# Attention operand stack: interleaved row order of the split Q/K copies, reshaped load DMAs, and an earlier place for the loads in the plan

A Trainium2 kernel in raw Bass, reviewed for correctness before it was run.

## The reference

~~~python
import numpy as np
import jax
import jax.numpy as jnp
def _softmax(x, axis=-1):
    return jax.nn.softmax(x, axis=axis)
def _gelu(x):
    return jax.nn.gelu(x, approximate=True)
def _silu(x):
    return jax.nn.silu(x)
def _sigmoid(x):
    return jax.nn.sigmoid(x)
def _layernorm(x, axis=-1, eps=1e-05):
    m = jnp.mean(x, axis=axis, keepdims=True)
    v = jnp.var(x, axis=axis, keepdims=True)
    return (x - m) / jnp.sqrt(v + eps)
def _scatter_add(tgt, idx, src, axis=0):
    return tgt.at[idx].add(src)
def _segment_sum(src, seg, n):
    return jax.ops.segment_sum(src, seg, n)
kernel_name = 'mk_seq_preln_d1_jaxref_r4_bb7288'
def setup_inputs(seed: int=0):
    np.random.seed(seed)
    _w = jnp.asarray
    def _L0_attn_setup():
        import jax, jax.numpy as jnp
        import numpy as np
        import math
        IN_DIM = 256
        LATENT_DIM = 64
        OUT_DIM = 256
        def _kaiming(key, fan_out, fan_in):
            std = math.sqrt(2.0 / fan_in)
            return jax.random.normal(key, (fan_out, fan_in), dtype=jnp.float32) * std
        key = jax.random.key(seed)
        kx, kt, kp, kg = jax.random.split(key, 4)
        x = jax.random.normal(kx, (8, 1024, IN_DIM), dtype=jnp.float32)
        W_theta = _kaiming(kt, LATENT_DIM, IN_DIM)
        W_phi = _kaiming(kp, LATENT_DIM, IN_DIM)
        W_g = _kaiming(kg, OUT_DIM, IN_DIM)
        return {'x': x, 'W_theta': W_theta, 'W_phi': W_phi, 'W_g': W_g}
    _L0_attn_in = _L0_attn_setup()
    def _L0_ffn_setup():
        import jax, jax.numpy as jnp
        import numpy as np
        HID = 256
        NH = 16
        NKV = 4
        HD = HID // NH
        E = 8
        TOPK = 2
        FFN = 512
        EPS = 1e-05
        THETA = 10000.0
        def _rmsnorm(x, w):
            var = jnp.mean(x * x, axis=-1, keepdims=True)
            return x * jax.lax.rsqrt(var + EPS) * w
        def _rope_tables(S):
            inv_freq = 1.0 / THETA ** (jnp.arange(0, HD, 2, dtype=jnp.float32) / HD)
            freqs = jnp.arange(S, dtype=jnp.float32)[:, None] * inv_freq[None, :]
            emb = jnp.concatenate([freqs, freqs], axis=-1)
            return (jnp.cos(emb), jnp.sin(emb))
        def _apply_rope(t, cos, sin):
            t1, t2 = jnp.split(t, 2, axis=-1)
            rot = jnp.concatenate([-t2, t1], axis=-1)
            return t * cos[None, :, None, :] + rot * sin[None, :, None, :]
        key = jax.random.key(seed)
        ks = jax.random.split(key, 6)
        B, S = (1, 512)
        x = jax.random.normal(ks[0], (B, S, HID), dtype=jnp.float32)
        wqkv = jax.random.normal(ks[1], ((NH + 2 * NKV) * HD, HID), dtype=jnp.float32) * 0.02
        wo = jax.random.normal(ks[2], (HID, NH * HD), dtype=jnp.float32) * 0.02
        gate_w = jax.random.normal(ks[3], (E, HID), dtype=jnp.float32) * 0.02
        w13 = jax.random.normal(ks[4], (E, 2 * FFN, HID), dtype=jnp.float32) * 0.02
        w2 = jax.random.normal(ks[5], (E, HID, FFN), dtype=jnp.float32) * 0.02
        return {'x': x, 'ln1_w': jnp.ones((HID,), jnp.float32), 'ln2_w': jnp.ones((HID,), jnp.float32), 'wqkv': wqkv, 'wo': wo, 'gate_w': gate_w, 'w13': w13, 'w2': w2}
    _L0_ffn_in = _L0_ffn_setup()
    _d = {'L0_attn_x': _L0_attn_in['x'], 'L0_attn_W_theta': _L0_attn_in['W_theta'], 'L0_attn_W_phi': _L0_attn_in['W_phi'], 'L0_attn_W_g': _L0_attn_in['W_g'], 'L0_ffn_ln1_w': _L0_ffn_in['ln1_w'], 'L0_ffn_ln2_w': _L0_ffn_in['ln2_w'], 'L0_ffn_wqkv': _L0_ffn_in['wqkv'], 'L0_ffn_wo': _L0_ffn_in['wo'], 'L0_ffn_gate_w': _L0_ffn_in['gate_w'], 'L0_ffn_w13': _L0_ffn_in['w13'], 'L0_ffn_w2': _L0_ffn_in['w2']}
    _x0 = _d['L0_attn_x']
    _d['L0_attn_x'] = jax.random.normal(jax.random.fold_in(jax.random.key(seed), 1), (4, 1024, 256), dtype=_x0.dtype)
    del _x0
    return _d
def reference(L0_attn_x, L0_attn_W_theta, L0_attn_W_phi, L0_attn_W_g, L0_ffn_ln1_w, L0_ffn_ln2_w, L0_ffn_wqkv, L0_ffn_wo, L0_ffn_gate_w, L0_ffn_w13, L0_ffn_w2):
    def _L0_attn_ref(x, W_theta, W_phi, W_g):
        import jax, jax.numpy as jnp
        import numpy as np
        import math
        IN_DIM = 256
        LATENT_DIM = 64
        OUT_DIM = 256
        def _kaiming(key, fan_out, fan_in):
            std = math.sqrt(2.0 / fan_in)
            return jax.random.normal(key, (fan_out, fan_in), dtype=jnp.float32) * std
        theta_x = jnp.einsum('bnf,lf->bnl', x, W_theta)
        phi_x = jnp.einsum('bnf,lf->bnl', x, W_phi)
        fun_g_x = jnp.einsum('bnf,of->bno', x, W_g)
        scale = 1.0 / math.sqrt(IN_DIM)
        att = jnp.einsum('bnl,bml->bnm', theta_x, phi_x) * scale
        return jnp.einsum('bnm,bmo->bno', att, fun_g_x)
    def _L0_ffn_ref(x, ln1_w, ln2_w, wqkv, wo, gate_w, w13, w2):
        import jax, jax.numpy as jnp
        import numpy as np
        HID = 256
        NH = 16
        NKV = 4
        HD = HID // NH
        E = 8
        TOPK = 2
        FFN = 512
        EPS = 1e-05
        THETA = 10000.0
        def _rmsnorm(x, w):
            var = jnp.mean(x * x, axis=-1, keepdims=True)
            return x * jax.lax.rsqrt(var + EPS) * w
        def _rope_tables(S):
            inv_freq = 1.0 / THETA ** (jnp.arange(0, HD, 2, dtype=jnp.float32) / HD)
            freqs = jnp.arange(S, dtype=jnp.float32)[:, None] * inv_freq[None, :]
            emb = jnp.concatenate([freqs, freqs], axis=-1)
            return (jnp.cos(emb), jnp.sin(emb))
        def _apply_rope(t, cos, sin):
            t1, t2 = jnp.split(t, 2, axis=-1)
            rot = jnp.concatenate([-t2, t1], axis=-1)
            return t * cos[None, :, None, :] + rot * sin[None, :, None, :]
        B, S, _ = x.shape
        h = _rmsnorm(x, ln1_w)
        qkv = jnp.einsum('bsh,oh->bso', h, wqkv)
        q = qkv[..., :NH * HD].reshape(B, S, NH, HD)
        k = qkv[..., NH * HD:(NH + NKV) * HD].reshape(B, S, NKV, HD)
        v = qkv[..., (NH + NKV) * HD:].reshape(B, S, NKV, HD)
        cos, sin = _rope_tables(S)
        q = _apply_rope(q, cos, sin)
        k = _apply_rope(k, cos, sin)
        groups = NH // NKV
        k = jnp.repeat(k, groups, axis=2)
        v = jnp.repeat(v, groups, axis=2)
        scale = HD ** (-0.5)
        scores = jnp.einsum('bqhd,bkhd->bhqk', q, k) * scale
        causal = jnp.tril(jnp.ones((S, S), dtype=bool))
        scores = jnp.where(causal[None, None], scores, jnp.finfo(scores.dtype).min)
        probs = jax.nn.softmax(scores, axis=-1)
        attn = jnp.einsum('bhqk,bkhd->bqhd', probs, v).reshape(B, S, NH * HD)
        x = x + jnp.einsum('bso,ho->bsh', attn, wo)
        h = _rmsnorm(x, ln2_w).reshape(-1, HID)
        T = h.shape[0]
        logits = jnp.einsum('th,eh->te', h, gate_w)
        rprobs = jax.nn.softmax(logits.astype(jnp.float32), axis=-1)
        topw, topi = jax.lax.top_k(rprobs, TOPK)
        topw = topw / jnp.sum(topw, axis=-1, keepdims=True)
        wfull = jnp.zeros((T, E), jnp.float32).at[jnp.arange(T)[:, None], topi].set(topw)
        wfull = wfull.astype(h.dtype)
        out = jnp.zeros((T, HID), h.dtype)
        for e in range(E):
            w1 = w13[e, :FFN]
            w3 = w13[e, FFN:]
            g = jax.nn.silu(h @ w1.T) * (h @ w3.T)
            out = out + jnp.einsum('tf,hf->th', g, w2[e]) * wfull[:, e:e + 1]
        return x + out.reshape(B, S, HID)
    x = L0_attn_x
    x = x + _L0_attn_ref(_layernorm(x, axis=-1), L0_attn_W_theta, L0_attn_W_phi, L0_attn_W_g)
    x = x + _L0_ffn_ref(_layernorm(x, axis=-1), L0_ffn_ln1_w, L0_ffn_ln2_w, L0_ffn_wqkv, L0_ffn_wo, L0_ffn_gate_w, L0_ffn_w13, L0_ffn_w2)
    return x
_drawn_inputs = setup_inputs
def setup_inputs(seed=0):
    import zlib
    import numpy as np
    out = dict(_drawn_inputs(seed))
    spreads = {'L0_ffn_ln1_w': (1.0, 0.6), 'L0_ffn_ln2_w': (1.0, 0.6)}
    factors = {'L0_ffn_wqkv': 8.0,
     'L0_ffn_wo': 8.0,
     'L0_ffn_gate_w': 8.0,
     'L0_ffn_w13': 8.0,
     'L0_ffn_w2': 8.0}
    for name, (base, spread) in spreads.items():
        noise = np.random.default_rng([zlib.crc32(name.encode()), seed]).standard_normal(out[name].shape)
        drawn = base * np.exp(spread * noise) if base else spread * noise
        out[name] = jnp.asarray(drawn.astype(out[name].dtype))
    for name, factor in factors.items():
        out[name] = (out[name] * factor).astype(out[name].dtype)
    return out
~~~

## The kernel before

This version passed the check below.

Parts that the change does not touch are left out, as marked.

~~~python
from contextlib import ExitStack
import numpy as np
import concourse.bass as bass
from concourse import mybir
F32 = mybir.dt.float32
BF16 = mybir.dt.bfloat16
I32 = mybir.dt.int32
U32 = mybir.dt.uint32
ALU = mybir.AluOpType
ACT = mybir.ActivationFunctionType
AX = mybir.AxisListType
P = 128
NBATCH, SEQ, D = 4, 1024, 256
KD = D // P
TPB = SEQ // P
NTILE = NBATCH * TPB
LATENT = 64
NH, NKV, HD = 16, 4, 16
GRP = NH // NKV
QK = (NH + NKV) * HD
QKV = (NH + 2 * NKV) * HD
NE, TOPK, FFN = 8, 2, 512
KF = FFN // P
EPS = 1e-5
CH = 512
QR = SEQ // CH
TPR = CH // P
THETA = 10000.0
HK = NKV * HD // 2
KPARTS = (3, 2, 1)
STACK = sum(KPARTS) * HD
NMAX = 2
MASKED = -1e38
NSTACK = 3
GROUPS = ((0, 1, 2), (3,))
RW = D + 2
NOWHERE = 1 << 20
PAD_BLOCKS = 4
NROW = max(len(g) for g in GROUPS) * TPB
NBLK, NYOUT = 7, 4
def n_blocks(batches):
    return (TOPK * len(batches) * SEQ + NE * (P - 1)) // P
NB = [n_blocks(g) for g in GROUPS]
WORK = [(gi, c) for gi in range(len(GROUPS)) for c in range(NB[gi])]
HEAD_GROUPS = [(b, g) for b in range(NBATCH) for g in range(NKV)]
# ... lines 46 to 55 left out
RSQRT_STEPS = 12
# ... lines 57 to 59 left out
def plan():
    order = []
    count = {}
    def put(step):
        order.append(step)
        count[step[0]] = count.get(step[0], 0) + 1
# ... lines 66 to 68 left out
    def advance(gen):
# ... lines 70 to 72 left out
        return step is not False
    def drain(gen):
        while advance(gen):
            pass
# ... lines 77 to 190 left out
    def weights():
        for k in range(KD):
            for x in range(NE):
                yield ("w13", k, x)
        while count.get("base", 0) < (NBATCH - 1) * TPB:
            yield None
        for x in range(EARLY):
            yield ("w2", x)
    def fill_rows():
        for gi in range(len(GROUPS)):
            for i in range(-(-NB[gi] // PAD_BLOCKS)):
                yield ("fill", gi, i)
    def sides(b):
        if b:
            yield from closing(b - 1)
        if b + 1 < NBATCH:
            yield from project(b + 1)
        else:
            yield from route(0)
            for x in range(EARLY, NE):
                yield ("w2", x)
    put(("pair",))
    drain(project(0))
    put(("stack", 0, 1))
    drain(max_pass(0, 0, 0))
    late, filling = max_pass(0, 0, 1), fill_rows()
    for _ in range(10):
        advance(late)
    background = weights()
    def first_group():
        yield from attend(0, 0, 0)
        while advance(late):
            pass
        yield from attend(0, 0, 1)
    def both(b, g):
        for r in range(QR):
            yield from attend(b, g, r)
    def both_max(b, g):
        for r in range(QR):
            yield from max_pass(b, g, r)
    for n, (b, g) in enumerate(HEAD_GROUPS):
        if g == 0:
            side, side_rate = sides(b), {0: 1.0, NBATCH - 1: 3.0}.get(b, 1.8)
        work = both(b, g) if n else first_group()
        ahead = both_max(*HEAD_GROUPS[n + 1]) if n + 1 < len(HEAD_GROUPS) else iter(())
        ahead_due = side_due = 0.0
        for k, step in enumerate(work):
            if step:
                put(step)
            if n == 0 and (advance(late) or advance(late)):
                continue
            if b == NBATCH - 1 and k % 8 == 0:
                advance(background)
            if k % 20 == 0:
                advance(filling)
            ahead_due += 0.83
            side_due += side_rate
            while ahead_due >= 1:
                advance(ahead)
                ahead_due -= 1
            while side_due >= 1:
                advance(side)
                side_due -= 1
            advance_norms()
            if k == 45 and n + 2 < len(HEAD_GROUPS):
                if g == 2 and b + 1 < NBATCH:
                    drain(side)
                put(("stack", *HEAD_GROUPS[n + 2]))
        drain(ahead)
    while held:
        put(held_pv())
    drain(side)
    drain(background)
    put(("experts",))
    def last_side():
        yield from closing(NBATCH - 1)
        yield from route(1)
    def experts():
        n = len(WORK)
        for w in range(4):
            put(("fetch", w))
        put(("blockT", 0))
        for w in range(n + 1):
            if w < n:
                put(("up", w, 0))
                yield w
            if w >= 1:
                put(("gatedT", w - 1))
            if w + 1 < n:
                put(("blockT", w + 1))
            if w < n:
                yield w
                put(("up", w, 1))
                yield w
            if w >= 1:
                put(("down", w - 1))
            if w + 4 < n:
                put(("fetch", w + 4))
            yield w
    side, side_due = last_side(), 0.0
    for w in experts():
        advance_norms()
        side_due += 1.6
        while side_due >= 1 and w < NB[0] - 6:
            advance(side)
            side_due -= 1
        if w >= NB[0] - 6:
            assert not advance(side), "the second group's rows come too late"
    return order
EARLY = (KD * D * 2 + KD * QKV + TPB * D + TPB * NKV * 32 + 2 * CH) // (KF * D)
class Queue:
    def __init__(self, engine, sem):
        self.engine, self.sem, self.passed = engine, sem, {}
    def wait_ge(self, name, n):
        if n > self.passed.get(name, 0):
            self.passed[name] = n
            self.engine.wait_ge(self.sem[name], n)
def slot(name, depth, m, parts=1):
    return f"{name}{m % depth}", 16 * parts * (m // depth + 1)
def mega_kernel(nc, x, wtheta, wphi, wgT, ln1, ln2, wqkvT, woT, gateT, w13T, w2T,
                rope_q, rope_k, eye, tri, ids, out):
    with ExitStack() as ctx:
# ... lines 313 to 317 left out
        def sb(name, shape, dt=F32):
            return ctx.enter_context(nc.sbuf_tensor(name, shape, dt))[:]
# ... lines 320 to 399 left out
        def places(gi):
            nt = len(GROUPS[gi]) * TPB
            wk, wts = routing[gi][8], routing[gi][7]
            return (wk[:, 0:nt], wk[:, nt:2 * nt]), (wts[:, 0:nt], wts[:, nt:2 * nt])
        bank = [ctx.enter_context(nc.psum_tensor(f"bank{i}", [P, CH], F32))[:] for i in range(8)]
# ... lines 405 to 414 left out
        for step in order:
            if step[0] == "experts":
                banks, taken = [6, 7], 0
            if step[0] not in emptied or step[0] == "gram" and step[2]:
                continue
            i = banks[taken % len(banks)]
            taken += 1
            turn[step] = bank[i], free.get(i)
            free[i] = emptied[step[0]](step)
        recips = nc.dram_tensor("recips", [NBATCH * NKV * QR, GRP, CH], F32, kind="Internal").ap()
        parts = [nc.dram_tensor(f"qk_parts{b}", [3, QK, SEQ], BF16, kind="Internal").ap() for b in range(NBATCH)]
        rows = [nc.dram_tensor(f"routed{i}", [n * P, RW], F32, kind="Internal").ap() for i, n in enumerate(NB)]
# ... lines 427 to 429 left out
        def kview(w):
            return w.rearrange("(k p) n -> p k n", p=P)
        def q_rows(b, qp):
            return parts[b][qp, 0:NH * HD, :].rearrange("(i g h) t -> g i h t", g=NKV, h=GRP)
        names = ["load_eye", "load_latent", "load_wg", "load_wqkv", "load_rope", "load_tri", "load_ids", "load_ln2", "load_wo", "load_gate",
                 "x_half0", "x_half1", "set", "ids2", "first_stack0", "first_stack1", "stack0", "stack1", "stack2",
                 "pair_mm", "xnT_mm", "gram_mm", "square_mm", "x1_mm", "hT_mm", "v_mm", "k_mm", "q1_mm", "q2_mm", "max_mm", "maxT_mm",
                 "score_mm", "pv_mm", "wo_mm", "h2T_mm", "gate_mm", "rank_mm", "blockT_mm", "up_mm", "gatedT_mm", "down_mm",
                 "pair_out", "xnT_out", "gram_out", "square_out", "hT_out", "v_out", "split_hi", "split_mid", "exp", "pv_out", "h2T_out",
                 "weight_exp", "silu", "gatedT_out",
                 "const", "wqkv", "stats", "aggr", "norm1", "xn", "x1", "stats2", "aggr2", "norm2", "h", "rope", "split_sum", "split_res", "split_lo",
                 "max", "mxc", "neg", "recip", "norm", "x2", "stats3", "aggr3", "norm3", "h2", "logits", "route", "rank_out", "weight",
                 "blockT_out", "gated", "y", "mask", "base", "add_out"]
        for name, depth in (("split_store", 4), ("max_load", 2), ("sums_load", 2), ("recips_store", 2), ("spread", 2), ("pack", 2),
                            ("base_store", 4), ("w13_load", 4), ("w2_load", 4), ("block_load", 6), ("pad_store", 2), ("scatter", 6)):
            names += [f"{name}{i}" for i in range(depth)]
        sem = {n: ctx.enter_context(nc.semaphore(n)) for n in names}
        def buffer_loaded(q, b, g, r):
            n = b * NKV + g
            if n == 0:
                for c in range(r + 1):
                    q.wait_ge(f"first_stack{c}", 16 * (len(KPARTS) + sum(KPARTS)))
            else:
                q.wait_ge(f"stack{n % NSTACK}", 16 * 2 * len(KPARTS) * (n // NSTACK + (n % NSTACK > 0)))
        def landed(q, name, depth, n):
            for m in range(max(n - depth, 0), n):
                q.wait_ge(*slot(name, depth, m))
        def split_unit(b, c, u):
            return (b * QR + c) * 3 + u
        def chunk(b, g, r):
            return (b * NKV + g) * QR + r
        def scatters(gi):
            return sum(TOPK * len(g) * TPB for g in GROUPS[:gi + 1])
        def routed(gi, part):
            n = sum(sum(route_steps(i)) for i in range(gi))
            first, second = route_steps(gi)
            return n + {"hot": first, "places": first + 3 + NE + 14, "all": first + second}[part]
        block = ctx.enter_context(nc.Block())
        @block.sync
        def _(e):
            q = Queue(e, sem)
            def load_x(b):
                for i in range(2):
                    half = slice(i * TPB // 2, (i + 1) * TPB // 2)
                    q.wait_ge(f"x_half{i}", 16 * b)
                    if b > 1:
# ... lines 476 to 483 left out
            e.dma_start(ln1_s, ln1.rearrange("(k p) -> p k", p=P), allow_slow_non_contiguous=True).then_inc(sem["load_wqkv"], 16)
            for dst, src in ((cosT, rope_q[0]), (sinT, rope_q[1]), (cosK[0:NKV * HD, :], rope_k[0]), (sinK[0:NKV * HD, :], rope_k[1])):
                e.dma_start(dst, src).then_inc(sem["load_rope"], 16)
            e.dma_start(tri_in.rearrange("p (a b) -> p a b", a=2), tri).then_inc(sem["load_tri"], 16)
# ... lines 488 to 494 left out
                q.wait_ge("q2_mm", last["q2_mm"])
                q.wait_ge("split_lo", last["k_mm"] * 3)
                q.wait_ge("rope", 7 * last["k_mm"])
                landed(q, "split_store", 4, last["k_mm"] * 3)
            for step in order:
                stage, *at = step
                if stage == "load_x" and at[0]:
                    load_x(at[0])
                elif stage == "split" and at[3] == 4:
                    b, c, u, _ = at
                    m, cols = split_unit(b, c, u), slice(c * CH, (c + 1) * CH)
                    r0, n = ((NH * HD, 2 * HK), (0, P), (P, P))[u]
                    q.wait_ge(*slot("split_store", 4, m - 4))
                    q.wait_ge("split_mid", m + 1)
                    q.wait_ge("split_lo", m + 1)
                    e.dma_start(parts[b][:, r0:r0 + n, cols].rearrange("s r t -> r s t"), splits[m % 2][0:n]).then_inc(sem[f"split_store{m % 4}"], 16)
                elif stage == "first_stack":
                    c, = at
                    cols, to = slice(c * CH, (c + 1) * CH), 0
                    landed(q, "split_store", 4, 3 * (c + 1))
                    for qp, nk in enumerate(KPARTS):
                        e.dma_start(stack[0][to:to + nk * HD, GRP, cols], parts[0][0:nk, NH * HD:QK:NKV, cols]).then_inc(sem[f"first_stack{c}"], 16)
                        for _ in range(nk):
                            e.dma_start(stack[0][to:to + HD, 0:GRP, cols], q_rows(0, qp)[0][:, :, cols]).then_inc(sem[f"first_stack{c}"], 16)
                            to += HD
                elif stage == "stack":
                    b, g = at
                    n, to = b * NKV + g, 0
                    s = stack[n % NSTACK]
                    landed(q, "split_store", 4, 3 * QR * (b + 1))
                    if n >= NSTACK:
                        done = n - NSTACK
                        q.wait_ge("score_mm", nth["score", done // NKV, done % NKV, QR - 1, SEQ // P - 1, GRP - 1])
                        q.wait_ge("max_mm", nth["max", done // NKV, done % NKV, QR - 1, len(max_units(QR - 1)) - 1])
                    for qp, nk in enumerate(KPARTS):
                        rows_to = slice(to, to + nk * HD)
                        to += nk * HD
                        e.dma_start(s[rows_to, 0:GRP, :].rearrange("p h t -> p (h t)"),
                                    q_rows(b, qp)[g].rearrange("i h t -> i (h t)").unsqueeze(0).broadcast_to([nk, HD, GRP * SEQ])
                                    ).then_inc(sem[f"stack{n % NSTACK}"], 16)
                        e.dma_start(s[rows_to, GRP, :], parts[b][0:nk, NH * HD + g:QK:NKV, :]).then_inc(sem[f"stack{n % NSTACK}"], 16)
                elif stage == "maxT":
                    b, g, r = at
                    m, s = chunk(b, g, r), stack[(b * NKV + g) % NSTACK]
                    q.wait_ge(*slot("max_load", 2, m - 2, 8))
                    q.wait_ge("neg", 3 * nth[step])
                    for c in range(NMAX):
                        for hh in range(GRP):
                            e.dma_start(s[STACK + c:STACK + c + 1, hh, r * CH:(r + 1) * CH], mneg_parts[hh * TPR:(hh + 1) * TPR, c, :]
                                        ).then_inc(sem[f"max_load{m % 2}"], 16)
                elif stage == "sums":
                    m = chunk(*at)
                    q.wait_ge("pv_out", m + 1)
                    q.wait_ge(*slot("recips_store", 2, m - 2))
                    e.dma_start(sums[m % 2], heads_out[m % 2][HD:P:32, :]).then_inc(sem[f"sums_load{m % 2}"], 16)
                elif stage == "recip":
                    m = chunk(*at)
                    q.wait_ge("recip", m + 1)
                    e.dma_start(recips[m].rearrange("h (p c) -> (h p) c", c=sums[0].shape[1]), sums[m % 2]).then_inc(sem[f"recips_store{m % 2}"], 16)
                elif stage == "spread":
                    m = chunk(*at)
                    q.wait_ge(*slot("recips_store", 2, m))
                    q.wait_ge("const", 4)
                    q.wait_ge("norm", m)
                    e.dma_start(recip_rows, recips[m].unsqueeze(1).broadcast_to([GRP, 32, CH])).then_inc(sem[f"spread{m % 2}"], 16)
                elif stage == "norm":
                    b, g, r = at
                    m = chunk(b, g, r)
                    k, row = divmod(g * GRP * HD, P)
                    q.wait_ge("norm", m + 1)
                    q.wait_ge(*slot("pack", 2, m - 2, GRP))
                    q.wait_ge("wo_mm", TPB * b)
                    for hh in range(GRP):
                        e.dma_start(attnT[row + hh * HD:row + (hh + 1) * HD, k, r * CH:(r + 1) * CH], heads_out[m % 2][32 * hh:32 * hh + HD, :]
                                    ).then_inc(sem[f"pack{m % 2}"], 16)
                elif stage == "base":
                    b, j = at
                    m = b * TPB + j
                    q.wait_ge(*slot("base_store", 4, m - 4))
                    q.wait_ge("base", m + 1)
                    e.dma_start(out_t[m], x1[b % 2][:, j]).then_inc(sem[f"base_store{m % 4}"], 16)
                elif stage == "fill":
                    gi, i = at
                    m = nth[step] - 1
                    to = rows[gi].rearrange("(n p) c -> p n c", p=P)[:, i * PAD_BLOCKS:min((i + 1) * PAD_BLOCKS, NB[gi])]
                    q.wait_ge(*slot("pad_store", 2, m - 2))
                    q.wait_ge("set", 2)
                    e.dma_start(to, pad.unsqueeze(1).broadcast_to([P, to.shape[1], RW])).then_inc(sem[f"pad_store{m % 2}"], 16)
                elif stage == "w13":
                    k, ex = at
                    m = nth[step] - 1
                    projected()
                    q.wait_ge(*slot("w13_load", 4, m - 4))
                    e.dma_start(w13_s[:, k, ex * 2 * FFN:(ex + 1) * 2 * FFN], w13T[k * P:(k + 1) * P, ex, :]).then_inc(sem[f"w13_load{m % 4}"], 16)
                elif stage == "w2":
                    ex, = at
                    m = nth[step] - 1
                    projected()
                    q.wait_ge(*slot("w2_load", 4, m - 4))
                    landed(q, "base_store", 4, (NBATCH - 1) * TPB)
                    q.wait_ge("pv_mm", nth["pv", NBATCH - 2, NKV - 1, QR - 1, SEQ // P - 1])
                    if ex >= EARLY:
                        q.wait_ge("route", routed(0, "all"))
# ... lines 598 to 603 left out
                elif stage == "fetch":
# ... lines 605 to 607 left out
                    if w >= 6:
                        q.wait_ge(*slot("block_load", 6, w - 6))
                    if w >= NBLK:
                        q.wait_ge("blockT_mm", w - NBLK + 1)
                        q.wait_ge("y", w - NBLK + 1)
                        q.wait_ge("add_out", 16 * (w - NBLK + 1))
                    e.dma_start(blocks[w % NBLK], rows[gi][c * P:(c + 1) * P, :]).then_inc(sem[f"block_load{w % 6}"], 16)
            q.wait_ge("add_out", 16 * len(WORK))
            landed(q, "base_store", 4, NTILE)
        @block.gpsimd
        def _(e):
# ... lines 619 to 631 left out
            for v in v1:
                setting()
                e.memset(v[:, :, :, HD:HD + 1], 1.0).then_inc(sem["set"], 1)
            for s in stack:
                setting()
                e.memset(s[STACK:STACK + NMAX, GRP, :], 1.0).then_inc(sem["set"], 1)
            setting()
            q.wait_ge("load_ids", 16)
# ... lines 640 to 646 left out
            for step in order:
# ... lines 648 to 678 left out
                elif stage == "scatter":
                    gi, s, c = at
                    m = nth[step] - 1
                    t = GROUPS[gi][0] * TPB + c
                    q.wait_ge(*slot("scatter", 6, m - 6))
                    q.wait_ge("weight", nth["weight", gi, s])
                    landed(q, "pad_store", 2, sum(-(-n // PAD_BLOCKS) for n in NB[:gi + 1]))
# ... lines 686 to 688 left out
                elif stage == "down":
# ... lines 690 to 694 left out
                    e.indirect_dma_start(out_rows, bass.IndirectOffsetOnAxis(ap=blocks[w % NBLK].bitcast(I32)[:, D:D + 1], axis=0), youts[w % NYOUT], None,
                                         bounds_check=NBATCH * SEQ - 1, oob_is_err=False, compute_op=ALU.add).then_inc(sem["add_out"], 16)
            q.wait_ge("add_out", 16 * len(WORK))
        @block.scalar
        def _(e):
            q = Queue(e, sem)
            for step in order:
# ... lines 702 to 720 left out
                elif stage == "v":
# ... lines 722 to 724 left out
                    if b > 1:
                        q.wait_ge("pv_mm", nth["pv", b - 2, NKV - 1, QR - 1, SEQ // P - 1])
                    e.activation(v1[b % 2][:, :, :, 0:HD], turn[step][0].rearrange("p (t g c) -> p t g c", t=TPB, g=NKV), ACT.Copy
                                 ).then_inc(sem["v_out"], 1)
                elif stage == "split" and at[3] in (1, 3):
                    b, c, u, i = at
                    m, n = split_unit(b, c, u), (2 * HK, P, P)[u]
                    if i == 1:
                        q.wait_ge("split_sum", m + 1)
                        q.wait_ge(*slot("split_store", 4, m - 2))
                        e.activation(splits[m % 2][0:n, 0], qk32[0:n], ACT.Copy).then_inc(sem["split_hi"], 1)
                    else:
                        q.wait_ge("split_res", m + 1)
                        e.activation(splits[m % 2][0:n, 1], qres[0:n], ACT.Copy).then_inc(sem["split_mid"], 1)
                elif stage == "score":
# ... lines 740 to 742 left out
                    q.wait_ge("pv_mm", m - 1)
                    e.activation(probs[m % 2][:, hh, q0:CH], turn[step][0][:, q0:CH], ACT.Exp, scale=float(HD) ** -0.5).then_inc(sem["exp"], 1)
                elif stage == "pv":
                    b, g, r, kt = at
                    if kt == (r + 1) * TPR - 1:
                        m = chunk(b, g, r)
                        q.wait_ge("pv_mm", nth[step])
                        q.wait_ge(*slot("pack", 2, m - 2, GRP))
                        e.activation(heads_out[m % 2], pv_bank, ACT.Copy).then_inc(sem["pv_out"], 1)
                elif stage == "h2T":
# ... lines 753 to 771 left out
        def _(e):
# ... lines 773 to 827 left out
            def route(gi):
# ... lines 829 to 840 left out
                else:
                    q.wait_ge("rope", 7 * NBATCH * QR)
                    landed(q, "pad_store", 2, last["fill"])
                in_chain(n)
# ... lines 845 to 861 left out
                in_chain(n)
                e.tensor_tensor(e1v, iota_e, q1.unsqueeze(2).broadcast_to([P, nt, NE]), ALU.is_equal).then_inc(sem[n], 1)
                yield
                in_chain(n)
                e.tensor_tensor(e2v, iota_e, q2.unsqueeze(2).broadcast_to([P, nt, NE]), ALU.is_equal).then_inc(sem[n], 1)
                yield
                in_chain(n)
# ... lines 869 to 915 left out
                in_chain(n)
                e.scalar_tensor_tensor(posv, startb.unsqueeze(1).broadcast_to([P, nt, NE]), float(P), posv, ALU.mult, ALU.add).then_inc(sem[n], 1)
                yield
                in_chain(n)
# ... lines 920 to 952 left out
            for step in order:
# ... lines 954 to 981 left out
                elif stage == "x1":
# ... lines 983 to 985 left out
                    q.wait_ge("xn", TPB * (b + 1))
                    e.tensor_tensor(to, grid(turn[step][0], 2), to, ALU.add).then_inc(sem["x1"], 1)
                elif stage == "stats2":
                    b, j = at
# ... lines 990 to 1006 left out
                elif stage == "k_mm":
                    b, c = at
                    cols, n, bk = slice(c * CH, (c + 1) * CH), split_unit(b, c, 0), turn[step][0]
                    lo, hi = slice(0, HK), slice(HK, 2 * HK)
                    q.wait_ge("k_mm", nth[step])
                    q.wait_ge("load_rope", 64)
                    q.wait_ge("split_sum", n)
                    e.tensor_tensor(rot1[0:2 * HK], bk[0:2 * HK, :], cosK[0:2 * HK, cols], ALU.mult).then_inc(sem["rope"], 1)
                    e.tensor_tensor(rot2[lo], bk[hi, :], sinK[lo, cols], ALU.mult).then_inc(sem["rope"], 1)
                    e.tensor_tensor(rot2[hi], bk[lo, :], sinK[hi, cols], ALU.mult).then_inc(sem["rope"], 1)
                elif stage == "q2_mm":
                    b, c = at
                    cols, n = slice(c * CH, (c + 1) * CH), split_unit(b, c, 0)
                    first, second = turn["q1_mm", b, c][0], turn[step][0]
                    q.wait_ge("q1_mm", nth[step])
                    q.wait_ge("q2_mm", nth[step])
                    q.wait_ge("split_sum", n - 1)
                    e.tensor_tensor(rot3, first, cosT[:, cols], ALU.mult).then_inc(sem["rope"], 1)
                    e.tensor_tensor(rot4, second, sinT[:, cols], ALU.mult).then_inc(sem["rope"], 1)
                    q.wait_ge("split_sum", n + 1)
                    e.tensor_tensor(rot1, second, cosT[:, cols], ALU.mult).then_inc(sem["rope"], 1)
                    e.tensor_tensor(rot2, first, sinT[:, cols], ALU.mult).then_inc(sem["rope"], 1)
                elif stage == "split" and at[0] == 0 and at[3] in (0, 4):
                    b, c, u, i = at
                    m, n = split_unit(b, c, u), (2 * HK, P, P)[u]
                    r1, r2 = rots[u == 1]
                    sp3 = splits[m % 2]
                    if i == 0:
                        q.wait_ge("rope", 7 * (b * QR + c) + (3, 5, 7)[u])
                        q.wait_ge("split_res", m)
                        e.tensor_tensor(qk32[0:n], r1[0:n], r2[0:n], (ALU.add, ALU.subtract, ALU.add)[u]).then_inc(sem["split_sum"], 1)
                    else:
                        q.wait_ge("split_mid", m + 1)
                        e.tensor_tensor(sp3[0:n, 2], qres[0:n], sp3[0:n, 1], ALU.subtract).then_inc(sem["split_lo"], 1)
                elif stage == "max":
                    b, g, r, u = at
                    j, k0, w, hs, diag, half = max_units(r)[u]
                    to = mx[:, half, :].rearrange("p (h j) -> p h j", h=GRP)[:, hs[0]:hs[-1] + 1, j % TPR]
                    q.wait_ge("max_mm", nth[step])
                    m = chunk(b, g, r)
                    q.wait_ge("maxT_mm", m if r else m - 1)
                    q.wait_ge("mxc", m // QR)
                    e.tensor_reduce(to, turn[step][0][:, 0:len(hs) * w].rearrange("p (h k) -> p h k", h=len(hs)), AX.X, ALU.max).then_inc(sem["max"], 1)
                elif stage == "maxT":
                    b, g, r = at
                    m, bk = chunk(b, g, r), turn[step][0]
                    if r:
                        q.wait_ge("max", nth["max", b, g, r, len(max_units(r)) - 1])
                        q.wait_ge("maxT_mm", m)
                        e.tensor_tensor(mxc, mx[:, 0], mx[:, 1], ALU.max).then_inc(sem["mxc"], 1)
                    q.wait_ge("maxT_mm", m + 1)
                    e.tensor_scalar(mneg, bk[0:16, 0:P], -1.0, None, ALU.mult).then_inc(sem["neg"], 1)
                    q.wait_ge("neg", 3 * m + 1)
                    if m:
                        q.wait_ge(*slot("max_load", 2, m - 1, 8))
                    e.tensor_copy(mneg_parts[:, 0], mneg).then_inc(sem["neg"], 1)
                    q.wait_ge("neg", 3 * m + 2)
                    e.tensor_tensor(mneg_parts[:, 1], mneg, mneg_parts[:, 0], ALU.subtract).then_inc(sem["neg"], 1)
                elif stage == "recip":
                    m = chunk(*at)
                    q.wait_ge(*slot("sums_load", 2, m))
                    e.reciprocal(sums[m % 2], sums[m % 2]).then_inc(sem["recip"], 1)
                elif stage == "norm":
                    m = chunk(*at)
                    q.wait_ge(*slot("spread", 2, m))
                    e.tensor_tensor(heads_out[m % 2], heads_out[m % 2], recip_rows, ALU.mult).then_inc(sem["norm"], 1)
                elif stage == "wo":
                    b, j = at
                    o, t = b % 2, b * TPB + j
                    hr = hrow[:, t % NROW, 0:D]
                    q.wait_ge("norm2", (2 * RSQRT_STEPS + 4) * (b + 1))
                    q.wait_ge("x2", 2 * t)
                    e.tensor_scalar(yrow, x1[o][:, j], mean1[:, o, j:j + 1], rstd[:, o, j:j + 1], ALU.subtract, ALU.mult).then_inc(sem["x2"], 1)
                    q.wait_ge("wo_mm", nth[step])
                    q.wait_ge("x2", 2 * t + 1)
                    q.wait_ge("set", 10)
# ... lines 1083 to 1086 left out
                    q.wait_ge("x2", 2 * t + 2)
                    q.wait_ge("aggr2", TPB * min(b + 2, NBATCH))
                    e.bn_stats(st[:, j], hr).then_inc(sem["stats3"], 1)
                elif stage == "aggr3":
# ... lines 1091 to 1109 left out
                elif stage == "rank":
                    gi, = at
                    bk, n8 = turn[step][0], len(GROUPS[gi]) * TPB * NE
                    q.wait_ge("rank_mm", gi + 1)
                    q.wait_ge("route", routed(gi, "hot"))
# ... lines 1115 to 1140 left out
        def _(e):
            q = Queue(e, sem)
            offset = {}
            for step in order:
# ... lines 1145 to 1199 left out
                elif stage == "v":
# ... lines 1201 to 1203 left out
                    for j in range(TPB):
                        for k in range(KD):
                            m = e.matmul(bk[:, j * NKV * HD:(j + 1) * NKV * HD], hT[:, k, j * P:(j + 1) * P], wqkv_s[:, k, QK:QKV],
                                         start=(k == 0), stop=(k == KD - 1))
                    m.then_inc(sem["v_mm"], 1)
                elif stage in ("k_mm", "q1_mm", "q2_mm"):
                    b, c = at
                    r0, n = {"k_mm": (NH * HD, 2 * HK), "q1_mm": (0, P), "q2_mm": (P, P)}[stage]
                    q.wait_ge("hT_out", TPB // 2 * (b + 1))
                    q.wait_ge("wqkv", KD)
# ... lines 1214 to 1216 left out
                elif stage == "max":
                    b, g, r, u = at
                    j, k0, w, hs, diag, _ = max_units(r)[u]
                    s = stack[(b * NKV + g) % NSTACK]
                    buffer_loaded(q, b, g, r)
                    q.wait_ge("const", 4)
                    for c, hh in enumerate(hs):
                        m = e.matmul(bk[:, c * w:(c + 1) * w], s[0:STACK, hh, j * P:(j + 1) * P], s[0:STACK, GRP, k0:k0 + w], start=True, stop=not diag)
                        if diag:
                            m = e.matmul(bk[:, (c + 1) * w - P:(c + 1) * w], identb, causal, start=False, stop=True)
                    m.then_inc(sem["max_mm"], 1)
                elif stage == "maxT":
                    b, g, r = at
                    if r:
                        q.wait_ge("mxc", b * NKV + g + 1)
                    else:
                        q.wait_ge("max", nth["max", b, g, r, len(max_units(r)) - 1])
                    e.transpose(bk[0:16, 0:P], mxc if r else mx[:, 0], ident).then_inc(sem["maxT_mm"], 1)
                elif stage == "score":
                    b, g, r, kt, hh = at
                    q0, s = max(kt * P - r * CH, 0), stack[(b * NKV + g) % NSTACK]
                    q.wait_ge(*slot("max_load", 2, chunk(b, g, r), 8))
                    q.wait_ge("set", 9)
                    e.matmul(bk[:, q0:CH], s[0:STACK + NMAX, GRP, kt * P:(kt + 1) * P], s[0:STACK + NMAX, hh, r * CH + q0:(r + 1) * CH],
                             start=True, stop=True).then_inc(sem["score_mm"], 1)
                elif stage == "pv":
                    b, g, r, kt = at
                    q0, nk, pb = max(kt * P - r * CH, 0), (r + 1) * TPR, probs[(nth[step] - 1) % 2]
                    q.wait_ge("exp", nth["score", b, g, r, kt, GRP - 1])
                    if kt >= r * TPR:
                        q.wait_ge("mask", nth["mask", b, g, r, kt])
                    q.wait_ge("v_out", b + 1)
                    if kt == 0:
                        q.wait_ge("pv_out", chunk(b, g, r))
                    for hh in range(GRP):
                        m = e.matmul(pv_bank[32 * hh:32 * hh + 32, q0:CH], v1[b % 2][:, kt, g, :], pb[:, hh, q0:CH], start=(kt == 0), stop=(kt == nk - 1))
                    m.then_inc(sem["pv_mm"], 1)
                elif stage == "wo":
                    b, j = at
                    for m in (NKV * QR * (b + 1) - 2, NKV * QR * (b + 1) - 1):
                        q.wait_ge(*slot("pack", 2, m, GRP))
                    q.wait_ge("load_wo", 16)
                    for k in range(KD):
# ... lines 1260 to 1274 left out
                elif stage == "rank":
                    gi, = at
                    n8 = len(GROUPS[gi]) * TPB * NE
                    q.wait_ge("route", routed(gi, "hot"))
                    q.wait_ge("const", 4)
                    e.matmul(bk[:, 0:n8], before, hot(gi), start=True, stop=True)
                    e.matmul(bk[:, n8:2 * n8], onesb, hot(gi), start=True, stop=True).then_inc(sem["rank_mm"], 1)
                elif stage == "experts":
                    q.wait_ge("exp", last["score"])
                    q.wait_ge("pv_out", NBATCH * NKV * QR)
                    q.wait_ge("max", last["max"])
                    q.wait_ge("neg", 3 * last["maxT"])
                    q.wait_ge("x2", 2 * (NBATCH - 1) * TPB)
                    q.wait_ge("logits", (NBATCH - 1) * TPB)
                    q.wait_ge("h2T_out", (NBATCH - 1) * TPB)
                    q.wait_ge("rank_out", 2)
                    q.wait_ge("rope", 7 * NBATCH * QR)
                elif stage == "blockT":
                    w, = at
                    q.wait_ge(*slot("block_load", 6, w))
                    for k in range(KD):
                        m = e.transpose(bk[:, k * P:(k + 1) * P], blocks[w % NBLK][:, k * P:(k + 1) * P], ident)
# ... lines 1297 to 1336 left out
def kernel(L0_attn_x, L0_attn_W_theta, L0_attn_W_phi, L0_attn_W_g, L0_ffn_ln1_w, L0_ffn_ln2_w,
# ... lines 1338 to 1357 left out
    args = [nc.dram_tensor(k, v.shape, mybir.dt.from_np(v.dtype), kind="ExternalInput").ap() for k, v in ins.items()]
    out = nc.dram_tensor("out_0", [NBATCH, SEQ, D], F32, kind="ExternalOutput").ap()
# ... lines 1360 to 1363 left out
~~~

## The change

The 96-row operand stack holds several copies of the bf16 parts of Q against matching parts of K. The change orders its rows index-major, copy-minor, so the outer dimension of each source is the 16 head indices rather than, for K and for the later groups' Q, 3, 2 or 1 copies, and each load can spread over all 16 DMA engines. The first group's loads become one broadcast DMA per head and part. Stack loads are also issued near the start of a head group (step 6, or step 45 where the next batch's projection must be drained first), so they land well before they are needed.

~~~diff
--- before.py
+++ after.py
@@ -236,8 +236,12 @@
         ahead_due = side_due = 0.0
         for k, step in enumerate(work):
             if step:
                 put(step)
+            if k == (45 if g == 2 else 6) and n + 2 < len(HEAD_GROUPS):
+                if g == 2 and b + 1 < NBATCH:
+                    drain(side)
+                put(("stack", *HEAD_GROUPS[n + 2]))
             if n == 0 and (advance(late) or advance(late)):
                 continue
             if b == NBATCH - 1 and k % 8 == 0:
                 advance(background)
@@ -251,12 +255,8 @@
             while side_due >= 1:
                 advance(side)
                 side_due -= 1
             advance_norms()
-            if k == 45 and n + 2 < len(HEAD_GROUPS):
-                if g == 2 and b + 1 < NBATCH:
-                    drain(side)
-                put(("stack", *HEAD_GROUPS[n + 2]))
         drain(ahead)
     while held:
         put(held_pv())
     drain(side)
@@ -447,9 +447,9 @@
         def buffer_loaded(q, b, g, r):
             n = b * NKV + g
             if n == 0:
                 for c in range(r + 1):
-                    q.wait_ge(f"first_stack{c}", 16 * (len(KPARTS) + sum(KPARTS)))
+                    q.wait_ge(f"first_stack{c}", 16 * len(KPARTS) * (1 + GRP))
             else:
                 q.wait_ge(f"stack{n % NSTACK}", 16 * 2 * len(KPARTS) * (n // NSTACK + (n % NSTACK > 0)))
         def landed(q, name, depth, n):
             for m in range(max(n - depth, 0), n):
@@ -512,12 +512,15 @@
                     c, = at
                     cols, to = slice(c * CH, (c + 1) * CH), 0
                     landed(q, "split_store", 4, 3 * (c + 1))
                     for qp, nk in enumerate(KPARTS):
-                        e.dma_start(stack[0][to:to + nk * HD, GRP, cols], parts[0][0:nk, NH * HD:QK:NKV, cols]).then_inc(sem[f"first_stack{c}"], 16)
-                        for _ in range(nk):
-                            e.dma_start(stack[0][to:to + HD, 0:GRP, cols], q_rows(0, qp)[0][:, :, cols]).then_inc(sem[f"first_stack{c}"], 16)
-                            to += HD
+                        rows_to = slice(to, to + nk * HD)
+                        to += nk * HD
+                        e.dma_start(stack[0][rows_to, GRP, cols], parts[0][0:nk, NH * HD:QK:NKV, cols].rearrange("s i t -> i s t")
+                                    ).then_inc(sem[f"first_stack{c}"], 16)
+                        for hh in range(GRP):
+                            e.dma_start(stack[0][rows_to, hh, cols], q_rows(0, qp)[0][:, hh, cols].unsqueeze(1).broadcast_to([HD, nk, CH])
+                                        ).then_inc(sem[f"first_stack{c}"], 16)
                 elif stage == "stack":
                     b, g = at
                     n, to = b * NKV + g, 0
                     s = stack[n % NSTACK]
@@ -528,16 +531,17 @@
                         q.wait_ge("max_mm", nth["max", done // NKV, done % NKV, QR - 1, len(max_units(QR - 1)) - 1])
                     for qp, nk in enumerate(KPARTS):
                         rows_to = slice(to, to + nk * HD)
                         to += nk * HD
+                        e.dma_start(s[rows_to, GRP, :], parts[b][0:nk, NH * HD + g:QK:NKV, :].rearrange("s i t -> i s t")
+                                    ).then_inc(sem[f"stack{n % NSTACK}"], 16)
                         e.dma_start(s[rows_to, 0:GRP, :].rearrange("p h t -> p (h t)"),
-                                    q_rows(b, qp)[g].rearrange("i h t -> i (h t)").unsqueeze(0).broadcast_to([nk, HD, GRP * SEQ])
+                                    q_rows(b, qp)[g].rearrange("i h t -> i (h t)").unsqueeze(1).broadcast_to([HD, nk, GRP * SEQ])
                                     ).then_inc(sem[f"stack{n % NSTACK}"], 16)
-                        e.dma_start(s[rows_to, GRP, :], parts[b][0:nk, NH * HD + g:QK:NKV, :]).then_inc(sem[f"stack{n % NSTACK}"], 16)
                 elif stage == "maxT":
                     b, g, r = at
                     m, s = chunk(b, g, r), stack[(b * NKV + g) % NSTACK]
-                    q.wait_ge(*slot("max_load", 2, m - 2, 8))
+                    q.wait_ge(*slot("max_load", 2, m - 2, NMAX * GRP))
                     q.wait_ge("neg", 3 * nth[step])
                     for c in range(NMAX):
                         for hh in range(GRP):
                             e.dma_start(s[STACK + c:STACK + c + 1, hh, r * CH:(r + 1) * CH], mneg_parts[hh * TPR:(hh + 1) * TPR, c, :]
@@ -1057,9 +1061,9 @@
                     q.wait_ge("maxT_mm", m + 1)
                     e.tensor_scalar(mneg, bk[0:16, 0:P], -1.0, None, ALU.mult).then_inc(sem["neg"], 1)
                     q.wait_ge("neg", 3 * m + 1)
                     if m:
-                        q.wait_ge(*slot("max_load", 2, m - 1, 8))
+                        q.wait_ge(*slot("max_load", 2, m - 1, NMAX * GRP))
                     e.tensor_copy(mneg_parts[:, 0], mneg).then_inc(sem["neg"], 1)
                     q.wait_ge("neg", 3 * m + 2)
                     e.tensor_tensor(mneg_parts[:, 1], mneg, mneg_parts[:, 0], ALU.subtract).then_inc(sem["neg"], 1)
                 elif stage == "recip":
@@ -1234,9 +1238,9 @@
                     e.transpose(bk[0:16, 0:P], mxc if r else mx[:, 0], ident).then_inc(sem["maxT_mm"], 1)
                 elif stage == "score":
                     b, g, r, kt, hh = at
                     q0, s = max(kt * P - r * CH, 0), stack[(b * NKV + g) % NSTACK]
-                    q.wait_ge(*slot("max_load", 2, chunk(b, g, r), 8))
+                    q.wait_ge(*slot("max_load", 2, chunk(b, g, r), NMAX * GRP))
                     q.wait_ge("set", 9)
                     e.matmul(bk[:, q0:CH], s[0:STACK + NMAX, GRP, kt * P:(kt + 1) * P], s[0:STACK + NMAX, hh, r * CH + q0:(r + 1) * CH],
                              start=True, stop=True).then_inc(sem["score_mm"], 1)
                 elif stage == "pv":
~~~

## The check

The check is the build for the chip, then a run in the instruction-level simulator with its race detector on. The run must end, and the outputs must be finite and agree with the reference within bounds. The ways it can end:

A. it passes
B. a data race: two accesses to the same memory (SBUF, PSUM or DRAM) that nothing orders, a PSUM bank conflict among them
C. a semaphore race: a wait that different increments can meet, or an increment or clear that is not ordered with a wait and can change what the wait sees
D. deadlock or hang: instructions wait on each other for ever, whether the build finds the cycle, the simulator stops, or the run times out
E. NaN or inf turns up in an output or on the way
F. wrong values: finite, but they differ from the reference by more than the check allows
G. a read of memory that was never written or still holds another tile's data, or an access out of bounds
H. the build refuses the kernel: no space, an operand or instruction that the hardware rules do not allow, or a check of the builder such as low-precision accumulation
I. the chip stops the program with an error

## The review, before the run

**Row layout (wrong values).** Q and K rows must pair up in the contraction.
- K is now `parts[b][0:nk, NH * HD + g:QK:NKV, :].rearrange("s i t -> i s t")`, so row `to + i*nk + s` holds K part s, index i.
- Q is `.unsqueeze(1).broadcast_to([HD, nk, GRP * SEQ])`, so the same row holds Q part qp, index i.
- The pairs are the same 96 products as before, permuted. `first_stack` uses the same order for both operands.
- `to` now advances once per part: 0, 48, 80, ending at 96 = `STACK`. The max rows 96 and 97 are not touched.
- The visible readers, the `max` and `score` matmuls, contract over all rows, so only the fp32 summation order can change. A routing near-tie could flip, but that is remote.

**DMA shapes (build).** A 2-D SBUF destination against a 3-D DRAM source was already used by the old K load. A middle broadcast into a 2-D tile is already used by `recips[m].unsqueeze(1).broadcast_to([GRP, 32, CH])`. The permuting rearrange on `parts` is already used by the split store. The last dimension stays contiguous. The per-head loop in `first_stack` avoids a fourth dimension. For nk = 1 the middle dimension is simply 1. The Trainium skill's DMA page takes the engine count from the slowest dimensions: 48 against 16 gives 16, where 48 against 3 gave 3.

**Semaphore counts.**
- `first_stack{c}`: three parts, each with one K and four Q DMAs, is 15 × 16 = 240. The wait is `16 * len(KPARTS) * (1 + GRP)` = 240.
- `stack{n % NSTACK}`: still 6 DMAs, 96 per load. The waits give 1 load for n = 1, 2 and 3, and 2 loads for n = 4.
- Loads n and n+3 share a semaphore. Load n+3 waits for the matmuls of group n, which themselves waited for all of load n, so their increments cannot mix.
- `NMAX * GRP` is 8, the old literal.

**Buffer reuse with the earlier load.** In group n the plan loads n+2 into the buffer of n-1. Sync waits for `score_mm` up to that group's last score and for `max_mm` up to its last max unit. These are its only visible readers. The n-1 scores were all emitted before group n's work starts, and for n > 1 its max pass ended with `drain(ahead)` one group earlier. Held PV steps read `probs` and `v1`, not the stack. Later max-row DMAs into the buffer follow the stack step on the same sync queue, so they inherit that wait. For n = 1, buffer 0 was filled by `first_stack`. The r = 1 max matmuls waited for both chunks, which orders the overwrite too.

**Source ready.** `landed(q, "split_store", 4, 3 * QR * (b + 1))` is unchanged. Groups 0 and 1 load groups 2 and 3 of the same batch, already projected. Group 2 loads the next batch at step 45, after `drain(side)`. Group 3 at step 6 comes after that drain. The last batch's groups 2 and 3 fail `n + 2 < len(HEAD_GROUPS)`.

**Plan and deadlock.** Sync now blocks sooner, on the last score of n-1. That score precedes the stack step in the plan. Its PE predecessors need the evacuation of chunk (n-1, 0), which needs the pack of chunk (n-2, 0), emitted long before. No cycle appears. The put now stands before the `continue` for n = 0, so the first group's late max pass cannot skip it. Each group has about 60 steps (48 scores and 12 PV), so both step 6 and step 45 occur. The drain moves by less than one iteration. PSUM banks are re-derived from the new order, each with its own release wait.

**Least trust.** The earlier load of buffer 2 at step 6 of the first group has no reuse wait because n < `NSTACK`. It is safe only if that buffer shares no memory with an early scratch buffer. The allocations are not shown, but buffer 1 is already loaded before the loop under the same assumption. The next weakest point is how the omitted `advance_norms` reacts to the shift around the drain.

Chances: A 88%, B 2.5%, C 1%, D 3%, E 0.5%, F 2.5%, G 0.5%, H 1.5%, I 0.5%.

Forecast: A

## The result

The version passed the check. It also gave the right result on a Trainium2 chip.

## An earlier try

An earlier version of this change deadlocked:

~~~text
DeadlockException: Deadlock detected!
simulate(): machine quiescent with 60 timeline(s) still parked — deadlock:
  core 0 I-1642: parked on SemWait { wait: SyncWait { sync_type: semaphore, id: 149, ant_name: Some("exp"), wait_mode: sem_ge_imm, wait_value: Some(52), wait_reg: None }, receive_overhead_ns: 35 }
  core 0 I-1644: parked on DeviceAcquire { device: Engine { engine: Pool, component: WAIT_STAGE }, role: OTHER, parts: DeviceParts { mask: 65535, mode: 0 } }
  core 0 I-1646: parked on DeviceAcquire { device: Engine { engine: Pool, component: WAIT_STAGE }, role: OTHER, parts: DeviceParts { mask: 65535, mode: 0 } }
  core 0 I-1648: parked on DeviceAcquire { device: Engine { engine: Pool, component: WAIT_STAGE }, role: OTHER, parts: DeviceParts { mask: 65535, mode: 0 } }
  core 0 I-1650: parked on DeviceAcquire { device: Engine { engine: Pool, component: WAIT_STAGE }, role: OTHER, parts: DeviceParts { mask: 65535, mode: 0 } }
  core 0 I-1652: parked on DeviceAcquire { device: Engine { engine: Pool, component: WAIT_STAGE }, role: OTHER, parts: DeviceParts { mask: 65535, mode: 0 } }
[cut]
~~~

From that version to this one:

~~~diff
--- before.py
+++ after.py
@@ -231,37 +231,37 @@
     for n, (b, g) in enumerate(HEAD_GROUPS):
         if g == 0:
             side, side_rate = sides(b), {0: 1.0, NBATCH - 1: 3.0}.get(b, 1.8)
         work = both(b, g) if n else first_group()
         ahead = both_max(*HEAD_GROUPS[n + 1]) if n + 1 < len(HEAD_GROUPS) else iter(())
         ahead_due = side_due = 0.0
         for k, step in enumerate(work):
             if step:
                 put(step)
+            if k == (45 if g == 2 else 6) and n + 2 < len(HEAD_GROUPS):
+                if g == 2 and b + 1 < NBATCH:
+                    drain(side)
+                put(("stack", *HEAD_GROUPS[n + 2]))
             if n == 0 and (advance(late) or advance(late)):
                 continue
             if b == NBATCH - 1 and k % 8 == 0:
                 advance(background)
             if k % 20 == 0:
                 advance(filling)
             ahead_due += 0.83
             side_due += side_rate
             while ahead_due >= 1:
                 advance(ahead)
                 ahead_due -= 1
             while side_due >= 1:
                 advance(side)
                 side_due -= 1
             advance_norms()
-            if k == (45 if g == 2 else 6) and n + 2 < len(HEAD_GROUPS):
-                if g == 2 and b + 1 < NBATCH:
-                    drain(side)
-                put(("stack", *HEAD_GROUPS[n + 2]))
         drain(ahead)
     while held:
         put(held_pv())
     drain(side)
     drain(background)
     put(("experts",))
     def last_side():
         yield from closing(NBATCH - 1)
         yield from route(1)
~~~

## Which parts matter

Each of these was run through the same check:

- the change without its part at lines 451 to 519 (from `q.wait_ge(f"first_stack{c}", 16 * (len(KPARTS) + sum(KPARTS)))`) of the kernel before: passed the check
- the change without its part at lines 532 to 535 (from `e.dma_start(s[rows_to, 0:GRP, :].rearrange("p h t -> p (h t)"),`) of the kernel before: passed the check
- the change without its part at lines 1061 to 1238 (from `q.wait_ge(*slot("max_load", 2, m - 1, 8))`) of the kernel before: passed the check

## Why

**The place of the stack load in the plan.** This decided between hang and pass. The earlier try had the same condition, `if k == (45 if g == 2 else 6) and n + 2 < len(HEAD_GROUPS):`, but at the end of the loop body. It stood behind `if n == 0 and (advance(late) or advance(late)):` and its `continue`. The printed diff between the two versions moves only this block.

In the first group, while the late max pass lasts, each step takes one step of it and then skips the rest of the body. Ten late steps are taken before the loop, so the body is still skipped at `k == 6` if the pass has at least 17. `max_units` is left out, so that length is inferred. Step 6 comes once, so the load of group 2 was never put into the plan.

The old `k == 45` was safe there. `first_group` runs `while advance(late):` to the end after `attend(0, 0, 0)`, whose 16 scores and 3 PV steps end well before step 45.

**How the missing load stops the machine.** In code order, group 2's max units are put while group 1 is worked, by the `ahead` generator. PE's max stage calls `buffer_loaded`. For n = 2 it waits for `stack2` at 16·2·3·(0 + 1) = 96. No load of group 2 exists to give those increments. The next load on that semaphore, for group 5, comes later in the plan and waits for group 2's own matmuls.

The parked wait on `exp` at 52 fits this. Group 0 has 4·(4 + 8) = 48 scores, so 52 is the fourth score of group 1. `ahead_due` passes 1 at the second step of group 1, so PE meets group 2's max unit before that fourth score. That the waiter is the mask step on Pool is inferred, since its lines are left out. This is a producer that was never emitted, not a cycle among emitted ones.

**Reuse of a stack buffer.** The load of group n + 2 overwrites the buffer of group n − 1. Sync waits for `nth["score", done // NKV, done % NKV, QR - 1, SEQ // P - 1, GRP - 1]` and for the last max unit. All those steps stand earlier in the plan than step 6 of group n.

**Row order.** Each row must hold the same head index i in Q and K. K's `.rearrange("s i t -> i s t")` and Q's `.unsqueeze(1).broadcast_to([HD, nk, GRP * SEQ])` both put index i, copy s at row `to + i*nk + s`. Changing one operand alone would mispair rows wherever nk exceeds 1, with no race to report it (not run).

The runs with a part left out support this. With the old `first_stack` block and the new `stack` loads, and the other way round, the check passed. The order is free per head group, as long as every load that fills that group's buffer agrees. That includes the two `first_stack` chunks, since queries of chunk 1 meet keys of chunk 0.

**Counts.** `first_stack` now issues 3·(1 + 4) = 15 DMAs, or 240, and the wait `16 * len(KPARTS) * (1 + GRP)` is 240. The old block gave 9 DMAs, or 144. Count and DMAs were reverted together, so the run does not show the mixed case. A wait for 240 against 144 would hang (not run). `NMAX * GRP` is 8, the old literal, and the run that kept the literal in two of its three places passed.

**Not settled.** The earlier place with the old DMA shapes throughout was not run. No timing is shown, so the hoped-for gain is open.

## On a chip

The version also gave the right result on a Trainium2 chip, so what the simulator left open about values is closed for that run. A simulator pass alone does not show how the 16 DMA engines finish against each other; the Trainium skill's page "DMA: Bandwidth & Descriptors" says that only the full increment means all data has landed, and the code waits for full totals of 240 and 96 per load. Whether the reshaped loads are faster rests on nothing shown.

## The review in hindsight

The forecast was right. The deciding step was: "The put now stands before the `continue` for n = 0, so the first group's late max pass cannot skip it." The earlier try differs from this version only in that placement, and it deadlocked, so the review closed exactly the place that mattered.

The row-order argument is supported as well. The review held that each load keeps the same products in a permuted order, and the two runs that left one load in the old order passed. Its counts of 240, 96 and 8 agree with the code, and the last is backed by the run that kept the literal in two of its three places.

The review named buffer 2's early load as least trustworthy because it has no reuse wait. That suspicion came to nothing, and the review gave a ground for that, though not a proof: buffer 1 is loaded still earlier under the same assumption. It did not work out what a skipped put would do, namely PE waiting on `stack2` for 96, but the verdict did not need it. No real flaw shows.

## What to carry to other kernels

When a one-shot action in a planning loop is tied to an exact step number, check every `continue` above it for each trip on which that step can fall, and count how long the skipping phase lasts. Moving the number earlier can put it inside that phase: here 45 was safe behind the `continue`, and 6 deadlocked until the block was moved above it. When the rows of a contraction are reordered, check that all loads whose rows meet in one contraction take the same order, the chunks of one buffer included; loads that never meet in a contraction need not agree with each other.
